# Masked causal cross-attention with residual, then a gated four-matmul feed-forward block

A Trainium2 kernel in raw Bass, and a series of changes to it. Each change is traced through the code, then its result is given.

The kernel runs four tiles of two batches each (512 tokens): layer norm, cross-attention with a causal and key mask, a residual add, a second norm, then a SiLU-gated layer, two GELU layers and a down projection. Each engine has its own program, with tile loops on sync, scalar, vector and tensor; all ordering between them comes from counting semaphores, most of whose thresholds grow with the tile index. The 22 weight pieces are copied in DRAM by `stage`, loaded into SBUF by `load_piece`, and tested by the scalar engine for non-zero low halves; gpsimd sums the tests into nine columns of `seg_flags`. The tensor engine reads one flag per segment and takes an F32R or an F32 branch, writing six rotating PSUM banks (`ring`) while two more (`att`) serve attention. During tile t's feed-forward work the engines also interleave the attention of tile t + 1.

## The inputs

The reference program's inputs, by name, type and shape:

~~~text
x: float32 [8, 256, 256]
ctx_1024: float32 [8, 256, 256]
mask_BxS2_ik1: int32 [8, 256]
L0_ffn_w1_w: float32 [1024, 256]
L0_ffn_w1_s: float32 [1024]
L0_ffn_w2_w: float32 [1024, 256]
L0_ffn_w2_s: float32 [1024]
L0_ffn_h1_w: float32 [1024, 1024]
L0_ffn_h1_s: float32 [1024]
L0_ffn_h2_w: float32 [1024, 1024]
L0_ffn_h2_s: float32 [1024]
L0_ffn_w3_w: float32 [256, 1024]
L0_ffn_w3_s: float32 [256]
~~~

## The kernel

This version passes the check below.

~~~python
from contextlib import ExitStack
import concourse.bass as bass
from concourse import mybir
F32 = mybir.dt.float32
F32R = mybir.dt.float32r
BF16 = mybir.dt.bfloat16
I32 = mybir.dt.int32
U16 = mybir.dt.uint16
ALU = mybir.AluOpType
ACT = mybir.ActivationFunctionType
RADD = bass.bass_isa.ReduceOp.add
P = 128
BATCH, SEQ, EMB, HID = 8, 256, 256, 1024
PAIR = 2
TOK = PAIR * SEQ
TILES = BATCH // PAIR
ROWS = TOK // P
EC = EMB // P
HC = HID // P
KEYS = P + SEQ
EPS = 1e-5
SCALE = float(EMB) ** -0.5
MASKED = -1.5e38
FLOOR = -1.0e37
PIECE = 1024
GU_P = 2 * EC * HID // PIECE
H_P = HC * HID // PIECE
DOWN_P = HC * EMB // PIECE
PIECES = GU_P + 2 * H_P + DOWN_P
GATE_UP_A, GATE_UP_B, HID1A, HID1B, HID1C, HID2A, HID2B, HID2C, DOWN = range(9)
HID1_CHUNKS = {HID1A: (0, 3), HID1B: (3, 5), HID1C: (5, 8)}
HID2_CHUNKS = {HID2A: (0, 3), HID2B: (3, 5), HID2C: (5, 8)}
SPANS = {GATE_UP_A: (0, GU_P // 2), GATE_UP_B: (GU_P // 2, GU_P), DOWN: (PIECES - DOWN_P, PIECES)}
SPANS.update({seg: (GU_P + a, GU_P + b) for seg, (a, b) in HID1_CHUNKS.items()})
SPANS.update({seg: (GU_P + H_P + a, GU_P + H_P + b) for seg, (a, b) in HID2_CHUNKS.items()})
RING = 6
CH = 3 * HC
def xattn_ffn(nc, x, ctx_rows_d, ctx_cols_d, mask_d, weights_d, scales_d, down_scale_d, out):
    staged_d = nc.dram_tensor("weights_staged", [PIECES, P, PIECE], F32).ap()
    x_v = x.rearrange("(t r p) d -> t p r d", p=P, r=ROWS)
    ctx_v = ctx_rows_d.rearrange("(t r p) d -> t p r d", p=P, r=ROWS)
    out_v = out.rearrange("(t r p) d -> t p r d", p=P, r=ROWS)
    stack = ExitStack()
    with stack:
        def sb(name, shape, dt=F32):
            return stack.enter_context(nc.sbuf_tensor(name, shape, dt))
        def sem(name):
            return stack.enter_context(nc.semaphore(name))
        weights = sb("weights", [P, PIECES, PIECE], F32R)
        h_hi = [sb(f"h_hi{n}", [P, HC, TOK], F32R) for n in range(2)]
        h_lo = [sb(f"h_lo{n}", [P, HC, TOK], F32R) for n in range(2)]
        xn_hi = sb("xn_hi", [P, EC, TOK], F32R)
        xn_lo = sb("xn_lo", [P, EC, TOK], F32R)
        x_in = sb("x_in", [P, ROWS, EMB])
        x_attn = sb("x_attn", [P, ROWS, EMB])
        residual = sb("residual", [P, ROWS, EMB])
        ctx_rows = sb("ctx_rows", [P, ROWS, EMB])
        ctx_cols = sb("ctx_cols", [P, EC, TOK])
        mask = sb("mask", [P, PAIR, KEYS])
        work = sb("work", [P, ROWS * EMB])
        turned = sb("turned", [P, EC * TOK])
        gate = sb("gate", [P, 2, TOK])
        act32 = sb("act32", [P, 3, TOK])
        down_scale = sb("down_scale", [P, EMB])
        scales = sb("scales", [P, 4, HC])
        ident = sb("ident", [P, P])
        tri = sb("tri", [P, P])
        scaled = sb("scaled", [P, 2, EMB])
        low_sums = sb("low_sums", [P, PIECES])
        seg_flags = sb("seg_flags", [P, len(SPANS)])
        stats = sb("stats", [P, ROWS, 6])
        mean_var = sb("mean_var", [P, ROWS, 2])
        var_eps = sb("var_eps", [P, ROWS])
        rstd = sb("rstd", [P, ROWS])
        minus_half = sb("minus_half", [P, ROWS])
        row_max = sb("row_max", [P, ROWS])
        neg_max = sb("neg_max", [P, ROWS])
        row_sum = sb("row_sum", [P, ROWS])
        zero_col = sb("zero_col", [P, 1])
        table_out = sb("table_out", [P, 2])
        inv_sum = sb("inv_sum", [P, ROWS])
        xn = work[:].rearrange("p (r d) -> p r d", r=ROWS)
        probs = work[:, 0:PAIR * KEYS].rearrange("p (b k) -> p b k", b=PAIR)
        q_cols = turned[:].rearrange("p (b c t) -> p b c t", b=PAIR, c=EC)
        test_out = scaled[:].rearrange("p n d -> p (n d)").bitcast(BF16)
        probs_t = turned[:, 0:PAIR * KEYS].rearrange("p (b k) -> p b k", b=PAIR)
        gate_scale, up_scale, h1_scale, h2_scale = (scales[:, n] for n in range(4))
        att = [stack.enter_context(nc.psum_tensor(f"att{n}", [P, 512], F32)) for n in range(2)]
        ring = [stack.enter_context(nc.psum_tensor(f"ring{n}", [P, 512], F32)) for n in range(RING)]
        staged = [sem(f"staged{n}") for n in range(PIECES)]
        loaded = [sem(f"loaded{n}") for n in range(PIECES)]
        scales_in = sem("scales_in")
        down_scale_in = sem("down_scale_in")
        x_loaded = [sem(f"x_loaded{b}") for b in range(PAIR)]
        ctx_cols_in = sem("ctx_cols_in")
        ctx_rows_in = sem("ctx_rows_in")
        mask_loaded = sem("mask_loaded")
        out_stored = sem("out_stored")
        ident_made = sem("ident_made")
        idle_made = sem("idle_made")
        tri_made = sem("tri_made")
        pool_step = sem("pool_step")
        rstd_ready = sem("rstd_ready")
        flag_ready = sem("flag_ready")
        low_summed = sem("low_summed")
        q_evacuated = sem("q_evacuated")
        probs_ready = sem("probs_ready")
        xn_hi_ready = sem("xn_hi_ready")
        residual_set = sem("residual_set")
        gate_done = sem("gate_done")
        hi_done = sem("hi_done")
        gelu_done = sem("gelu_done")
        stats_step = sem("stats_step")
        moments = sem("moments")
        xn_ready = sem("xn_ready")
        maxed = sem("maxed")
        mask_step = sem("mask_step")
        mask_made = sem("mask_made")
        neg_ready = sem("neg_ready")
        inv_ready = sem("inv_ready")
        probs_evac = [sem(f"probs_evac{b}") for b in range(PAIR)]
        x_attn_done = sem("x_attn_done")
        xn_split = sem("xn_split")
        gated = sem("gated")
        hi_made = sem("hi_made")
        split = sem("split")
        down_free = sem("down_free")
        result_done = sem("result_done")
        q_turned = sem("q_turned")
        scores_done = sem("scores_done")
        probs_turned = sem("probs_turned")
        attended = sem("attended")
        xn_turned = sem("xn_turned")
        gate_mm = sem("gate_mm")
        up_mm = sem("up_mm")
        hid_mm = sem("hid_mm")
        down_mm = sem("down_mm")
        def key_cols(q):
            return slice(0, P) if q == 0 else slice(P, KEYS)
        block = stack.enter_context(nc.Block())
        @block.sync
        def _(sp):
            def load_queries(t):
                for b in range(PAIR):
                    rows = slice(2 * b, 2 * b + 2)
                    sp.dma_start(x_in[:, rows], x_v[t][:, rows]).then_inc(x_loaded[b], 16)
            def load_keys(t):
                sp.dma_start(ctx_cols[:], ctx_cols_d[t]).then_inc(ctx_cols_in, 16)
            def load_mask(t):
                sp.dma_start(mask[:].bitcast(I32), mask_d[t].partition_broadcast(P)).then_inc(mask_loaded, 16)
            def load_values(t):
                sp.dma_start(ctx_rows[:], ctx_v[t]).then_inc(ctx_rows_in, 16)
            def load_next(t):
                sp.wait_ge(x_attn_done, ROWS * t)
                load_queries(t)
                load_keys(t)
                load_mask(t)
                load_values(t)
            def stage(n):
                sp.dma_start(staged_d[n], weights_d[n]).then_inc(staged[n], 16)
            def load_piece(n):
                sp.wait_ge(staged[n], 16)
                sp.dma_start(weights[:, n].bitcast(F32), staged_d[n]).then_inc(loaded[n], 16)
            def store(t):
                for r in range(ROWS):
                    sp.wait_ge(result_done, ROWS * t + r + 1)
                    sp.dma_start(out_v[t][:, r], residual[:, r]).then_inc(out_stored, 16)
            load_queries(0)
            load_keys(0)
            load_mask(0)
            stage(0)
            stage(1)
            load_values(0)
            load_piece(0)
            sp.dma_start(scales[:], scales_d).then_inc(scales_in, 16)
            load_piece(1)
            ahead = 2
            for n in range(2, 2 + ahead):
                stage(n)
            for n in range(2, PIECES):
                load_piece(n)
                if n + ahead < PIECES:
                    stage(n + ahead)
                if n == SPANS[HID1A][0]:
                    sp.dma_start(down_scale[:], down_scale_d.partition_broadcast(P)).then_inc(down_scale_in, 16)
                if n == SPANS[HID1B][0]:
                    sp.wait_ge(x_attn_done, ROWS)
                    load_queries(1)
                if n == SPANS[HID1C][1] - 1:
                    load_keys(1)
                    load_mask(1)
                    load_values(1)
            with sp.Fori(0, TILES - 2) as t:
                load_next(t + 2)
                store(t)
            for t in range(TILES - 2, TILES):
                store(t)
            sp.wait_ge(out_stored, 16 * ROWS * TILES)
        @block.gpsimd
        def _(pool):
            steps = [0]
            def chain(ins):
                ins.then_inc(pool_step, 1)
                steps[0] += 1
                pool.wait_ge(pool_step, steps[0])
            chain(nc.gpsimd.memset(ident[:], 0.0))
            nc.gpsimd.affine_select(out=ident[:], in_=ident[:], compare_op=ALU.not_equal, fill=1.0, base=0,
                                    pattern=[[-1, P]], channel_multiplier=1).then_inc(ident_made, 1)
            nc.gpsimd.memset(minus_half[:], -0.5).then_inc(ident_made, 1)
            chain(nc.gpsimd.memset(tri[:], 0.0))
            nc.gpsimd.affine_select(out=tri[:], in_=tri[:], compare_op=ALU.is_ge, fill=MASKED, base=0,
                                    pattern=[[-1, P]], channel_multiplier=1).then_inc(tri_made, 1)
            pool.wait_ge(ident_made, 2)
            def make_rstd(t, norm, rows=range(ROWS)):
                pool.wait_ge(moments, ROWS * (2 * t + norm) + rows[-1] + 1)
                cols = slice(rows[0], rows[-1] + 1)
                chain(nc.gpsimd.tensor_scalar(var_eps[:, cols], mean_var[:, cols, 1], 1.0, EPS, ALU.mult, ALU.add))
                nc.gpsimd.tensor_tensor(rstd[:, cols], var_eps[:, cols], minus_half[:, cols], op=ALU.pow
                                        ).then_inc(rstd_ready, len(rows))
            def combine_flag(seg):
                first, end = SPANS[seg]
                pool.wait_ge(low_summed, end)
                while end - first > 1:
                    h = (end - first) // 2
                    chain(nc.gpsimd.tensor_tensor(low_sums[:, first:first + h], low_sums[:, first:first + h],
                                                  low_sums[:, end - h:end], op=ALU.add))
                    end -= h
                nc.gpsimd.partition_all_reduce(seg_flags[:, seg:seg + 1], low_sums[:, first:first + 1], P, RADD
                                               ).then_inc(flag_ready, 1)
            make_rstd(0, 0, range(0, 2))
            make_rstd(0, 0, range(2, ROWS))
            make_rstd(0, 1, range(0, 2))
            combine_flag(GATE_UP_A)
            make_rstd(0, 1, range(2, ROWS))
            combine_flag(GATE_UP_B)
            combine_flag(HID1A)
            combine_flag(HID1B)
            make_rstd(1, 0)
            for seg in (HID1C, HID2A, HID2B, HID2C):
                combine_flag(seg)
            make_rstd(1, 1)
            combine_flag(DOWN)
            for t in range(2, TILES):
                make_rstd(t, 0)
                make_rstd(t, 1)
        @block.scalar
        def _(act):
            def test_piece(n):
                act.wait_ge(loaded[n], 16)
                if n:
                    act.wait_ge(low_summed, n)
                low = weights[:, n].bitcast(U16)[:, 0:2 * PIECE:2]
                nc.scalar.activation(test_out, low, ACT.Copy, accum_out=low_sums[:, n:n + 1]
                                     ).then_inc(low_summed, 1)
            def evacuate_q(t):
                for b in range(PAIR):
                    act.wait_ge(q_turned, PAIR * t + b + 1)
                    nc.scalar.activation(turned[:, b * 512:(b + 1) * 512], att[b][:], ACT.Copy, scale=SCALE
                                         ).then_inc(q_evacuated, 1)
            def exponentials(t):
                for n in range(ROWS):
                    b, cols = n // 2, key_cols(n % 2)
                    if n % 2 == 0:
                        act.wait_ge(neg_ready, PAIR * t + b + 1)
                    nc.scalar.activation(probs[:, b, cols], probs[:, b, cols], ACT.Exp, bias=neg_max[:, n:n + 1],
                                         accum_out=row_sum[:, n:n + 1]).then_inc(probs_ready, 1)
            def split_xn(t):
                for b in range(PAIR):
                    act.wait_ge(xn_turned, PAIR * t + b + 1)
                    nc.scalar.activation(xn_hi[:, :, b * SEQ:(b + 1) * SEQ],
                                         att[b][:].rearrange("p (c t) -> p c t", c=EC), ACT.Copy
                                         ).then_inc(xn_hi_ready, 1)
            def set_residual(t):
                act.wait_ge(x_attn_done, ROWS * (t + 1))
                if not isinstance(t, int) or t > 0:
                    act.wait_ge(out_stored, 16 * ROWS * t)
                nc.scalar.activation(residual[:], x_attn[:], ACT.Copy).then_inc(residual_set, 1)
            def hi_part(t, c):
                act.wait_ge(gated, HC * t + c + 1)
                nc.scalar.activation(h_hi[0][:, c], act32[:, c % 3], ACT.Copy).then_inc(hi_done, 1)
            def first_layer(t, tests=()):
                for c in range(HC + 1):
                    if c < HC:
                        act.wait_ge(gate_mm, HC * t + c + 1)
                        if c >= 2 or not isinstance(t, int) or t > 0:
                            act.wait_ge(gated, HC * t + c - 1)
                        nc.scalar.activation(gate[:, c % 2], ring[2 * c % RING][:], ACT.Silu,
                                             scale=gate_scale[:, c:c + 1]).then_inc(gate_done, 1)
                    if c >= 1:
                        hi_part(t, c - 1)
                    if c in (0, 2, 4) and tests:
                        test_piece(tests.pop(0))
            def gelu(t, layer, c):
                n = HC * (layer + 1) + c
                scale = (h1_scale, h2_scale)[layer]
                act.wait_ge(hid_mm, 2 * HC * t + HC * layer + c + 1)
                act.wait_ge(split, CH * t + n - 2)
                nc.scalar.activation(act32[:, n % 3], ring[(2 * HC + HC * layer + c) % RING][:], ACT.Gelu,
                                     scale=scale[:, c:c + 1]).then_inc(gelu_done, 1)
            def tile(t, tests=None, more=True):
                tests = tests or {}
                first_layer(t, tests.get("first layer", []))
                for layer in range(2):
                    for c in range(HC):
                        gelu(t, layer, c)
                        if (layer, c) == (0, 1):
                            set_residual(t)
                        for n in tests.get((layer, c), []):
                            test_piece(n)
                        if more and (layer, c) == (0, HID1_CHUNKS[HID1B][1] - 1):
                            evacuate_q(t + 1)
                        if more and (layer, c) == (0, HC - 1):
                            exponentials(t + 1)
                if more:
                    split_xn(t + 1)
                    load_table(1, ACT.Silu)
            def load_table(n, function):
                nc.scalar.activation(table_out[:, n:n + 1], zero_col[:], function)
            act.wait_ge(down_free, ROWS)
            load_table(0, ACT.Exp)
            evacuate_q(0)
            exponentials(0)
            act.wait_ge(probs_turned, PAIR)
            nc.scalar.activation(probs_t[:, 1], att[1][:, 0:KEYS], ACT.Copy).then_inc(probs_evac[1], 1)
            load_table(1, ACT.Silu)
            for n in range(*SPANS[GATE_UP_A]):
                test_piece(n)
            split_xn(0)
            for n in range(*SPANS[GATE_UP_B]):
                test_piece(n)
            act.wait_ge(scales_in, 16)
            tests = {"first layer": list(range(*SPANS[HID1A]))}
            after = ((0, 0), (0, 0), (0, 1), (0, 1), (0, 2), (0, 4), (0, 5), (0, 6),
                     (1, 0), (1, 1), (1, 2), (1, 3), (1, 3), (1, 5), (1, 6))
            for n, at in zip(range(SPANS[HID1B][0], PIECES), after, strict=True):
                tests.setdefault(at, []).append(n)
            tile(0, tests)
            with act.Fori(1, TILES - 1) as t:
                tile(t)
            tile(TILES - 1, more=False)
        @block.vector
        def _(dve):
            def norm_stats(r, src):
                nc.vector.bn_stats(out=stats[:, r], in_=src[:, r]).then_inc(stats_step, 1)
            def wait_stats(t, norm, r):
                dve.wait_ge(stats_step, ROWS * (2 * t + norm) + r + 1)
            def norm_moments(r):
                nc.vector.bn_aggr(out=mean_var[:, r], in_=stats[:, r]).then_inc(moments, 1)
            def normalise(t, norm, src, r):
                if r % 2 == 0:
                    dve.wait_ge(moments, ROWS * (2 * t + norm) + r + 2)
                    dve.wait_ge(rstd_ready, ROWS * (2 * t + norm) + (r + 2 if isinstance(t, int) and t == 0 else ROWS))
                nc.vector.tensor_scalar(xn[:, r], src[:, r], mean_var[:, r, 0:1], rstd[:, r:r + 1],
                                        ALU.subtract, ALU.mult).then_inc(xn_ready, 1)
            def make_mask(t):
                dve.wait_ge(mask_loaded, 16 * (t + 1))
                nc.vector.tensor_scalar(mask[:], mask[:].bitcast(I32), 0.0, MASKED, ALU.is_equal, ALU.mult
                                        ).then_inc(mask_step, 1)
                dve.wait_ge(mask_step, t + 1)
                for b in range(PAIR):
                    for at in (0, KEYS - P):
                        ins = nc.vector.tensor_tensor(mask[:, b, at:at + P], mask[:, b, at:at + P], tri[:],
                                                      op=ALU.add)
                ins.then_inc(mask_made, 1)
            def wait_scores(t):
                dve.wait_ge(mask_made, t + 1)
                dve.wait_ge(scores_done, PAIR * (t + 1))
            def mask_and_max(t, b):
                for n in (2 * b, 2 * b + 1):
                    cols = key_cols(n % 2)
                    nc.vector.tensor_tensor_reduce(out=probs[:, b, cols], in0=att[b][:, cols], in1=mask[:, b, cols],
                                                   scale=1.0, scalar=FLOOR, op0=ALU.add, op1=ALU.max,
                                                   accum_out=row_max[:, n:n + 1]).then_inc(maxed, 1)
                dve.wait_ge(maxed, ROWS * t + 2 * b + 2)
                nc.vector.tensor_scalar(neg_max[:, 2 * b:2 * b + 2], row_max[:, 2 * b:2 * b + 2], -1.0, None, ALU.mult
                                        ).then_inc(neg_ready, 1)
            def evacuate_probs(t, b):
                dve.wait_ge(probs_turned, PAIR * t + b + 1)
                nc.vector.tensor_copy(probs_t[:, b], att[b][:, 0:KEYS]).then_inc(probs_evac[b], 1)
            def add_attention(t, b):
                if b == 0:
                    dve.wait_ge(probs_ready, ROWS * (t + 1))
                    nc.vector.reciprocal(inv_sum[:], row_sum[:]).then_inc(inv_ready, 1)
                    dve.wait_ge(inv_ready, t + 1)
                if b == 0 and (not isinstance(t, int) or t > 0):
                    dve.wait_ge(residual_set, t)
                dve.wait_ge(attended, PAIR * t + b + 1)
                for r in (2 * b, 2 * b + 1):
                    nc.vector.scalar_tensor_tensor(out=x_attn[:, r], in0=att[b][:, (r % 2) * EMB:][:, 0:EMB],
                                                   scalar=inv_sum[:, r:r + 1], in1=x_in[:, r],
                                                   op0=ALU.mult, op1=ALU.add).then_inc(x_attn_done, 1)
            def stats_after_attention(t, b):
                for r in (2 * b, 2 * b + 1):
                    dve.wait_ge(x_attn_done, ROWS * t + r + 1)
                    norm_stats(r, x_attn)
            def moments_after_attention(t, b):
                for r in (2 * b, 2 * b + 1):
                    wait_stats(t, 1, r)
                    norm_moments(r)
            def split_xn(t, b):
                toks = slice(b * SEQ, (b + 1) * SEQ)
                dve.wait_ge(xn_hi_ready, PAIR * t + b + 1)
                nc.vector.tensor_tensor(xn_lo[:, :, toks], att[b][:].rearrange("p (c t) -> p c t", c=EC),
                                        xn_hi[:, :, toks].bitcast(F32), op=ALU.subtract).then_inc(xn_split, 1)
            def lo_part(t, n, buf, c):
                nc.vector.tensor_tensor(h_lo[buf][:, c], act32[:, n % 3], h_hi[buf][:, c].bitcast(F32),
                                        op=ALU.subtract).then_inc(split, 1)
            def first_layer(t):
                for c in range(HC + 1):
                    if c < HC:
                        dve.wait_ge(up_mm, HC * t + c + 1)
                        dve.wait_ge(gate_done, HC * t + c + 1)
                        if not isinstance(t, int) or CH * t + c - 2 > 0:
                            dve.wait_ge(split, CH * t + c - 2)
                        nc.vector.scalar_tensor_tensor(out=act32[:, c % 3], in0=ring[(2 * c + 1) % RING][:],
                                                       scalar=up_scale[:, c:c + 1], in1=gate[:, c % 2],
                                                       op0=ALU.mult, op1=ALU.mult).then_inc(gated, 1)
                    if c >= 1:
                        dve.wait_ge(hi_done, HC * t + c)
                        lo_part(t, c - 1, 0, c - 1)
            def split_hidden(t, layer, c):
                n = HC * (layer + 1) + c
                buf = (layer + 1) % 2
                dve.wait_ge(gelu_done, 2 * HC * t + HC * layer + c + 1)
                nc.vector.tensor_copy(h_hi[buf][:, c], act32[:, n % 3]).then_inc(hi_made, 1)
                dve.wait_ge(hi_made, 2 * HC * t + HC * layer + c + 1)
                lo_part(t, n, buf, c)
            def results(t):
                dve.wait_ge(down_scale_in, 16)
                dve.wait_ge(residual_set, t + 1)
                for r in range(ROWS):
                    bank = ring[(4 * HC + r) % RING]
                    dve.wait_ge(down_mm, ROWS * t + r + 1)
                    if r >= 2:
                        dve.wait_ge(result_done, ROWS * t + r - 1)
                    nc.vector.tensor_tensor(scaled[:, r % 2], bank[:, 0:EMB], down_scale[:], op=ALU.mult
                                            ).then_inc(down_free, 1)
                    dve.wait_ge(down_free, ROWS * (t + 1) + r + 1)
                    nc.vector.tensor_tensor(residual[:, r], residual[:, r], scaled[:, r % 2], op=ALU.add
                                            ).then_inc(result_done, 1)
            def tile(t, more=True):
                first_layer(t)
                for layer in range(2):
                    for c in range(HC):
                        at = (layer, c) if more else None
                        if at == (0, 1):
                            wait_stats(t + 1, 0, ROWS - 1)
                        if at == (0, HC - 1):
                            wait_scores(t + 1)
                        if at == (1, HID2_CHUNKS[HID2C][0]):
                            wait_stats(t + 1, 1, ROWS - 1)
                        split_hidden(t, layer, c)
                        if at == (0, 0):
                            for r in range(ROWS):
                                if r % 2 == 0:
                                    dve.wait_ge(x_loaded[r // 2], 16 * (t + 2))
                                norm_stats(r, x_in)
                        if at in ((0, 1), (1, HID2_CHUNKS[HID2C][0])):
                            for r in range(ROWS):
                                norm_moments(r)
                        if at == (0, 2):
                            for r in range(ROWS):
                                normalise(t + 1, 0, x_in, r)
                        if at == (0, 4):
                            make_mask(t + 1)
                        if at == (0, HC - 1):
                            for b in range(PAIR):
                                mask_and_max(t + 1, b)
                        if at == (1, HID2_CHUNKS[HID2A][1] - 1):
                            for b in range(PAIR):
                                evacuate_probs(t + 1, b)
                        if at == (1, HID2_CHUNKS[HID2B][1] - 1):
                            for b in range(PAIR):
                                add_attention(t + 1, b)
                                stats_after_attention(t + 1, b)
                        if at == (1, HID2_CHUNKS[HID2C][0] + 1):
                            for r in range(ROWS):
                                normalise(t + 1, 1, x_attn, r)
                if more:
                    for b in range(PAIR):
                        split_xn(t + 1, b)
                results(t)
            nc.vector.memset(zero_col[:], 0.0).then_inc(down_free, ROWS)
            nc.vector.memset(h_lo[0][:, 0].bitcast(F32), 0.0).then_inc(idle_made, 1)
            for b in range(PAIR):
                dve.wait_ge(x_loaded[b], 16)
                for r in (2 * b, 2 * b + 1):
                    norm_stats(r, x_in)
                for r in (2 * b, 2 * b + 1):
                    wait_stats(0, 0, r)
                    norm_moments(r)
            for r in range(ROWS):
                normalise(0, 0, x_in, r)
            dve.wait_ge(tri_made, 1)
            make_mask(0)
            dve.wait_ge(mask_made, 1)
            for b in range(PAIR):
                dve.wait_ge(scores_done, b + 1)
                mask_and_max(0, b)
            evacuate_probs(0, 0)
            for b in range(PAIR):
                add_attention(0, b)
                stats_after_attention(0, b)
                moments_after_attention(0, b)
            for r in range(ROWS):
                normalise(0, 1, x_attn, r)
            for b in range(PAIR):
                split_xn(0, b)
            dve.wait_ge(scales_in, 16)
            tile(0)
            with dve.Fori(1, TILES - 1) as t:
                tile(t)
            tile(TILES - 1, more=False)
        @block.tensor
        def _(pe):
            def turn_rows(t, norm, done):
                for b in range(PAIR):
                    for r in (2 * b, 2 * b + 1):
                        pe.wait_ge(xn_ready, ROWS * (2 * t + norm) + r + 1)
                        for c in range(EC):
                            at = c * SEQ + r % 2 * P
                            ins = nc.tensor.transpose(att[b][:, at:at + P], xn[:, r, c * P:(c + 1) * P], ident[:])
                    ins.then_inc(done, 1)
            def scores(t):
                pe.wait_ge(ctx_cols_in, 16 * (t + 1))
                for b in range(PAIR):
                    pe.wait_ge(q_evacuated, PAIR * t + b + 1)
                    for q in range(2):
                        cols = key_cols(q)
                        for c in range(EC):
                            ins = nc.tensor.matmul(att[b][:, cols], q_cols[:, b, c, q * P:(q + 1) * P],
                                                   ctx_cols[:, c, b * SEQ:b * SEQ + (q + 1) * P],
                                                   start=(c == 0), stop=(c == EC - 1))
                    ins.then_inc(scores_done, 1)
            def turn_probs(t, b):
                pe.wait_ge(probs_ready, ROWS * t + 2 * b + 2)
                for n in range(KEYS // P):
                    ins = nc.tensor.transpose(att[b][:, n * P:(n + 1) * P], probs[:, b, n * P:(n + 1) * P],
                                              ident[:])
                ins.then_inc(probs_turned, 1)
            def attend(t, b):
                if b == 0:
                    pe.wait_ge(ctx_rows_in, 16 * (t + 1))
                pe.wait_ge(probs_evac[b], t + 1)
                for q in range(2):
                    for k in range(q + 1):
                        n = k + q
                        ins = nc.tensor.matmul(att[b][:, q * EMB:(q + 1) * EMB],
                                               probs_t[:, b, n * P:(n + 1) * P], ctx_rows[:, 2 * b + k],
                                               start=(k == 0), stop=(k == q))
                ins.then_inc(attended, 1)
            def gate_and_up(t, chunks, dt):
                ahead = [c for c in chunks if c < RING // 2]
                order = [(c, b, slice(b * SEQ, (b + 1) * SEQ)) for b in range(PAIR) for c in ahead]
                order += [(c, None, slice(0, TOK)) for c in chunks if c not in ahead]
                for c, b, toks in order:
                    if c == 0:
                        pe.wait_ge(xn_split, PAIR * t + b + 1)
                    elif c in ahead and b == 0:
                        pe.wait_ge(down_free, ROWS * t + 2 * c)
                    elif b is None:
                        pe.wait_ge(gated, HC * t + c - 2)
                    for which, done in ((0, gate_mm), (1, up_mm)):
                        bank = ring[(2 * c + which) % RING]
                        for k in range(EC):
                            at = ((c % 2 * 2 + which) * EC + k) * P
                            w = weights[:, c // 2, at:at + P].bitcast(dt)
                            for part in (xn_hi, xn_lo):
                                ins = nc.tensor.matmul(bank[:, toks], w, part[:, k, toks].bitcast(dt),
                                                       start=(k == 0 and part is xn_hi),
                                                       stop=(k == EC - 1 and part is xn_lo))
                        if toks.stop == TOK:
                            ins.then_inc(done, 1)
            def hidden(t, layer, chunks, dt):
                src = layer % 2
                for c in chunks:
                    if c == 0 and layer == 0:
                        pe.wait_ge(gated, HC * t + HC - 2)
                    elif c == 0:
                        pe.wait_ge(gelu_done, 2 * HC * t + HC - RING + 1)
                    elif c >= RING:
                        pe.wait_ge(gelu_done, 2 * HC * t + HC * layer + c - RING + 1)
                    bank = ring[(2 * HC + HC * layer + c) % RING]
                    for k in range(HC):
                        if c == 0:
                            pe.wait_ge(split, CH * t + HC * layer + k + 1)
                        w = weights[:, GU_P + H_P * layer + c, k * P:(k + 1) * P].bitcast(dt)
                        for part in (h_hi[src], h_lo[src]):
                            ins = nc.tensor.matmul(bank[:], w, part[:, k].bitcast(dt),
                                                   start=(k == 0 and part is h_hi[src]),
                                                   stop=(k == HC - 1 and part is h_lo[src]))
                    ins.then_inc(hid_mm, 1)
            def down(t, dt):
                last = HC - 1
                for r, chunks in ((0, range(last)), (1, range(last)), (0, (last,)), (1, (last,)),
                                  (2, range(HC)), (3, range(HC))):
                    bank = ring[(4 * HC + r) % RING]
                    if r < 2 and chunks[0] == 0:
                        pe.wait_ge(gelu_done, 2 * HC * t + 2 * HC - RING + 1 + r)
                    for k in chunks:
                        if r == 0:
                            pe.wait_ge(split, CH * t + 2 * HC + k + 1)
                        n, at = divmod(k * EMB, PIECE)
                        w = weights[:, GU_P + 2 * H_P + n, at:at + EMB].bitcast(dt)
                        for part in (h_hi[0], h_lo[0]):
                            ins = nc.tensor.matmul(bank[:, 0:EMB], part[:, k, r * P:(r + 1) * P].bitcast(dt), w,
                                                   start=(k == 0 and part is h_hi[0]),
                                                   stop=(k == last and part is h_lo[0]))
                    if chunks[-1] == last:
                        ins.then_inc(down_mm, 1)
            def segment(seg, products):
                pe.wait_ge(flag_ready, seg + 1)
                flag = pe.value_load(seg_flags[0:1, seg:seg + 1].bitcast(I32), min_val=0, max_val=2**31 - 1)
                with pe.If(flag == 0):
                    products(F32R)
                with pe.Else():
                    products(F32)
            def tile(t, more=True):
                def hidden_segment(seg, layer, span):
                    segment(seg, lambda dt: hidden(t, layer, range(*span), dt))
                segment(GATE_UP_A, lambda dt: gate_and_up(t, range(HC // 2), dt))
                segment(GATE_UP_B, lambda dt: gate_and_up(t, range(HC // 2, HC), dt))
                hidden_segment(HID1A, 0, HID1_CHUNKS[HID1A])
                hidden_segment(HID1B, 0, HID1_CHUNKS[HID1B])
                if more:
                    turn_rows(t + 1, 0, q_turned)
                hidden_segment(HID1C, 0, HID1_CHUNKS[HID1C])
                if more:
                    scores(t + 1)
                hidden_segment(HID2A, 1, HID2_CHUNKS[HID2A])
                if more:
                    for b in range(PAIR):
                        turn_probs(t + 1, b)
                hidden_segment(HID2B, 1, HID2_CHUNKS[HID2B])
                if more:
                    for b in range(PAIR):
                        attend(t + 1, b)
                hidden_segment(HID2C, 1, HID2_CHUNKS[HID2C])
                if more:
                    turn_rows(t + 1, 1, xn_turned)
                segment(DOWN, lambda dt: down(t, dt))
            def stay_busy(n):
                for _ in range(n):
                    nc.tensor.matmul(ring[RING - 1][:], h_lo[0][:, 0, 0:P], h_lo[0][:, 0], start=True, stop=True)
            pe.wait_ge(idle_made, 1)
            stay_busy(10)
            pe.wait_ge(ident_made, 2)
            turn_rows(0, 0, q_turned)
            scores(0)
            stay_busy(2)
            turn_probs(0, 0)
            stay_busy(1)
            turn_probs(0, 1)
            for b in range(PAIR):
                attend(0, b)
            stay_busy(13)
            turn_rows(0, 1, xn_turned)
            stay_busy(2)
            with pe.Fori(0, TILES - 1) as t:
                tile(t)
            tile(TILES - 1, more=False)
def kernel(**inputs):
    import numpy as np
    import concourse.bacc as bacc
    from concourse.bass_utils import run_bass_kernel_spmd
    def chunked(w, chunks):
        w = np.asarray(w)
        return w.reshape(chunks, -1, w.shape[1] // P, P).transpose(0, 3, 2, 1)
    x = np.asarray(inputs["x"]).reshape(BATCH * SEQ, EMB)
    ctx = np.asarray(inputs["ctx_1024"])
    key_mask = np.asarray(inputs["mask_BxS2_ik1"])
    gate_up = np.stack([chunked(inputs["L0_ffn_w1_w"], HC), chunked(inputs["L0_ffn_w2_w"], HC)], axis=2)
    gate_up = gate_up.reshape(GU_P, 2, P, PIECE // 2).transpose(0, 2, 1, 3).reshape(GU_P, P, PIECE)
    hidden = [chunked(inputs[f"L0_ffn_h{n}_w"], HC).reshape(H_P, P, PIECE) for n in (1, 2)]
    down = chunked(inputs["L0_ffn_w3_w"], 1).reshape(P, DOWN_P, PIECE).transpose(1, 0, 2)
    scales = np.stack([np.asarray(inputs[f"L0_ffn_{n}_s"]).reshape(HC, P).T for n in ("w1", "w2", "h1", "h2")], axis=1)
    arrays = {
        "in_x": x,
        "in_ctx_rows": ctx.reshape(BATCH * SEQ, EMB),
        "in_ctx_cols": ctx.reshape(TILES, TOK, EC, P).transpose(0, 3, 2, 1),
        "in_mask": np.concatenate([key_mask[:, 0:P], key_mask], axis=1).reshape(TILES, PAIR * KEYS),
        "in_weights": np.concatenate([gate_up, *hidden, down]),
        "in_scales": scales,
        "in_down_scale": np.asarray(inputs["L0_ffn_w3_s"]),
    }
    arrays = {k: np.ascontiguousarray(a) for k, a in arrays.items()}
    nc = bacc.Bacc("TRN2", target_bir_lowering=False, num_devices=1)
    args = [nc.dram_tensor(k, a.shape, mybir.dt.from_np(a.dtype), kind="ExternalInput").ap() for k, a in arrays.items()]
    out = nc.dram_tensor("out_dram", (BATCH * SEQ, EMB), F32, kind="ExternalOutput").ap()
    xattn_ffn(nc, *args, out)
    results = run_bass_kernel_spmd(nc, [arrays], core_ids=[0])
    return results.results[0]["out_dram"].reshape(BATCH, SEQ, EMB)
~~~

## The check

Each version is built for the chip and then run in the instruction-level simulator with its race detector on. The run must end, and the outputs must be finite and agree with the reference within bounds. A version can fail by a data race (a PSUM bank conflict among them), a semaphore race, a deadlock, NaN or inf, wrong values, a read of memory that it has not written, or a refusal by the build. The simulator fills memory that was never written with NaN and refuses most reads of bytes that still belong to an earlier tile.

## Change 1, to the kernel above

~~~diff
--- before.py
+++ after.py
@@ -335,7 +335,7 @@
             for n, at in zip(range(SPANS[HID1B][0], PIECES), after, strict=True):
                 tests.setdefault(at, []).append(n)
             tile(0, tests)
-            with act.Fori(1, TILES - 1) as t:
+            for t in range(1, TILES - 1):
                 tile(t)
             tile(TILES - 1, more=False)
         @block.vector
@@ -508,7 +508,7 @@
                 split_xn(0, b)
             dve.wait_ge(scales_in, 16)
             tile(0)
-            with dve.Fori(1, TILES - 1) as t:
+            for t in range(1, TILES - 1):
                 tile(t)
             tile(TILES - 1, more=False)
         @block.tensor
@@ -656,7 +656,7 @@
             stay_busy(13)
             turn_rows(0, 1, xn_turned)
             stay_busy(2)
-            with pe.Fori(0, TILES - 1) as t:
+            for t in range(TILES - 1):
                 tile(t)
             tile(TILES - 1, more=False)
 def kernel(**inputs):
~~~

The change replaces the device loops over tiles on the scalar, vector and tensor engines with Python loops, so each tile is emitted separately with an integer t. Two things are to be checked: whether every wait guarded by isinstance(t, int) keeps the threshold its tile needs, and whether each value_load and pe.If in the repeated segment calls gets a register and reads its own seg_flags column.

`TILES` is 4, so the new loops give t = 1, 2 on scalar and vector and t = 0, 1, 2 on tensor. `set_residual` skips its out_stored wait only at integer 0; at t = 1, 2 it waits for out_stored 64 and 128. Scalar's `first_layer` has t > 0 and waits for gated 8t + c - 1 at every c. Vector's guard tests 24t + c - 2, which is at least 22. `add_attention` and `normalise` receive t + 1, hence 2 or 3, and keep residual_set >= that index and the `ROWS` form of rstd_ready. The tensor program has no such guard. Each threshold is the value its tile needs.

Nine segments over four tiles emit 36 `value_load` calls. Each `flag` is used only by the `pe.If` directly behind it, and `bacc.Bacc` assigns registers, so one flag is live at a time. The address `seg_flags[0:1, seg:seg + 1]` depends on seg alone. `combine_flag` writes columns 0 to 8 once each in that order, and the wait for flag_ready >= seg + 1 precedes every load, so each segment reads its own finished column.

Verdict: it passes the check.

Result: the version passed the check.

## Change 2, on top of change 1

~~~diff
--- before.py
+++ after.py
@@ -190,7 +190,7 @@
                     load_keys(1)
                     load_mask(1)
                     load_values(1)
-            with sp.Fori(0, TILES - 2) as t:
+            for t in range(TILES - 2):
                 load_next(t + 2)
                 store(t)
             for t in range(TILES - 2, TILES):
~~~

The change replaces the sync engine's device loop around load_next and store with a Python loop, so the DMAs of each tile are emitted separately. Two things are to be checked: whether load_next's wait on x_attn_done covers every reader of x_in, ctx_cols, mask and ctx_rows, and whether store(t) reaches out_stored without waiting on work that itself needs that store.

`load_next(2)` and `load_next(3)` wait for x_attn_done 8 and 12, the last `add_attention` rows of tiles 1 and 2, which the four buffers hold until then. x_in is read by `norm_stats`, `normalise` and that add; mask by `make_mask` and `mask_and_max`. All precede the final add on vector. `scores` reads ctx_cols and `attend` reads ctx_rows, and the add waits on attended. The Trainium skill's page "PSUM — Partial Sum Buffer" states that the VectorE queue is strict FIFO and that matmuls complete in program order, so the count covers every reader.

Sync now emits `load_next(2)`, `store(0)`, `load_next(3)`, `store(1)`, `store(2)`, `store(3)`. Count 8 is raised inside vector's `tile(0)`, before `results(0)`, and its one wait that could lead back to a store is residual_set >= 1, whose `set_residual(0)` skips out_stored. `store(0)` then needs result_done 1 to 4 from `results(0)`. `set_residual(1)` needs out_stored 64, four stores of 16, all issued before `load_next(3)`; count 12 follows from residual_set 2. No store waits on its own effect, and the total reaches 256.

Verdict: it passes the check.

Result: the version passed the check.

## Change 3, to the kernel above

~~~diff
--- before.py
+++ after.py
@@ -36,7 +36,6 @@
 RING = 6
 CH = 3 * HC
 def xattn_ffn(nc, x, ctx_rows_d, ctx_cols_d, mask_d, weights_d, scales_d, down_scale_d, out):
-    staged_d = nc.dram_tensor("weights_staged", [PIECES, P, PIECE], F32).ap()
     x_v = x.rearrange("(t r p) d -> t p r d", p=P, r=ROWS)
     ctx_v = ctx_rows_d.rearrange("(t r p) d -> t p r d", p=P, r=ROWS)
     out_v = out.rearrange("(t r p) d -> t p r d", p=P, r=ROWS)
@@ -46,7 +45,11 @@
             return stack.enter_context(nc.sbuf_tensor(name, shape, dt))
         def sem(name):
             return stack.enter_context(nc.semaphore(name))
-        weights = sb("weights", [P, PIECES, PIECE], F32R)
+        bytes_of_weights = 4 * PIECES * PIECE
+        weights_at = nc.sbuf_top - bytes_of_weights
+        weights_at -= weights_at % 64
+        weights_in = nc.alloc_sbuf_tensor_at("weights_in", [P, PIECES, PIECE], F32, offset=weights_at)
+        weights = nc.alloc_sbuf_tensor_at("weights", [P, PIECES, PIECE], F32R, offset=weights_at)
         h_hi = [sb(f"h_hi{n}", [P, HC, TOK], F32R) for n in range(2)]
         h_lo = [sb(f"h_lo{n}", [P, HC, TOK], F32R) for n in range(2)]
         xn_hi = sb("xn_hi", [P, EC, TOK], F32R)
@@ -87,7 +90,6 @@
         gate_scale, up_scale, h1_scale, h2_scale = (scales[:, n] for n in range(4))
         att = [stack.enter_context(nc.psum_tensor(f"att{n}", [P, 512], F32)) for n in range(2)]
         ring = [stack.enter_context(nc.psum_tensor(f"ring{n}", [P, 512], F32)) for n in range(RING)]
-        staged = [sem(f"staged{n}") for n in range(PIECES)]
         loaded = [sem(f"loaded{n}") for n in range(PIECES)]
         scales_in = sem("scales_in")
         down_scale_in = sem("down_scale_in")
@@ -137,6 +139,7 @@
         down_mm = sem("down_mm")
         def key_cols(q):
             return slice(0, P) if q == 0 else slice(P, KEYS)
+        assert nc.sbuf_bytes_remaining >= bytes_of_weights + 64
         block = stack.enter_context(nc.Block())
         @block.sync
         def _(sp):
@@ -156,11 +159,8 @@
                 load_keys(t)
                 load_mask(t)
                 load_values(t)
-            def stage(n):
-                sp.dma_start(staged_d[n], weights_d[n]).then_inc(staged[n], 16)
             def load_piece(n):
-                sp.wait_ge(staged[n], 16)
-                sp.dma_start(weights[:, n].bitcast(F32), staged_d[n]).then_inc(loaded[n], 16)
+                sp.dma_start(weights_in[:, n], weights_d[n]).then_inc(loaded[n], 16)
             def store(t):
                 for r in range(ROWS):
                     sp.wait_ge(result_done, ROWS * t + r + 1)
@@ -168,19 +168,12 @@
             load_queries(0)
             load_keys(0)
             load_mask(0)
-            stage(0)
-            stage(1)
             load_values(0)
             load_piece(0)
+            load_piece(1)
             sp.dma_start(scales[:], scales_d).then_inc(scales_in, 16)
-            load_piece(1)
-            ahead = 2
-            for n in range(2, 2 + ahead):
-                stage(n)
             for n in range(2, PIECES):
                 load_piece(n)
-                if n + ahead < PIECES:
-                    stage(n + ahead)
                 if n == SPANS[HID1A][0]:
                     sp.dma_start(down_scale[:], down_scale_d.partition_broadcast(P)).then_inc(down_scale_in, 16)
                 if n == SPANS[HID1B][0]:
@@ -249,7 +242,7 @@
                 act.wait_ge(loaded[n], 16)
                 if n:
                     act.wait_ge(low_summed, n)
-                low = weights[:, n].bitcast(U16)[:, 0:2 * PIECE:2]
+                low = weights_in[:, n].bitcast(U16)[:, 0:2 * PIECE:2]
                 nc.scalar.activation(test_out, low, ACT.Copy, accum_out=low_sums[:, n:n + 1]
                                      ).then_inc(low_summed, 1)
             def evacuate_q(t):
~~~

The change drops the staging copy through staged_d and loads weights_d straight into weights_in, an F32 tensor at the same fixed SBUF offset as the F32R tensor weights. Two things are to be checked: whether that fixed range is clear of every stack-allocated buffer, and whether the tensor engine's reads of weights see bytes loaded through weights_in, ordered by loaded, low_summed and flag_ready.

`bytes_of_weights` is 4 × 22 × 1024 = 90,112, and `weights_at` is that far below `nc.sbuf_top`, rounded down by less than 64. After the last `sb` call the assert demands 90,176 remaining bytes. The `sb` buffers total about 120,300 bytes per partition, so the stack ends under `weights_at` and the range is clear.

`load_piece` writes `weights_in[:, n]` and raises loaded[n] to 16. `test_piece` waits for that, reads weights_in and raises low_summed; `combine_flag` waits for it and raises flag_ready, which `segment` awaits. The order is complete. The reads are not: `gate_and_up` takes `w = weights[:, c // 2, at:at + P].bitcast(dt)`, and no line writes anything through weights.

The first matmul of `segment(GATE_UP_A, ...)` in tile 0 thus reads, under the name weights, bytes that still belong to the earlier tensor weights_in. `test_piece` met no such conflict because it reads through the writing name. The simulator refuses the matmul's read. On a chip the two names share addresses and the semaphores order the load, so only the simulator's ownership rule is broken.

Verdict: it reads memory that it has not written, or goes out of bounds.

Result: the version read memory that it had not written, or went out of bounds.

~~~text
RuntimeError: Attempt to read data for sbuf tensor weights_50 (id: 7) accessed memory that's potentially conflicting with
  - weights_in_49 (line 51, 
~~~

## Change 4, to the kernel above

~~~diff
--- before.py
+++ after.py
@@ -190,7 +190,7 @@
                     load_keys(1)
                     load_mask(1)
                     load_values(1)
-            with sp.Fori(0, TILES - 2) as t:
+            for t in range(TILES - 2):
                 load_next(t + 2)
                 store(t)
             for t in range(TILES - 2, TILES):
@@ -656,7 +656,7 @@
             stay_busy(13)
             turn_rows(0, 1, xn_turned)
             stay_busy(2)
-            with pe.Fori(0, TILES - 1) as t:
+            for t in range(TILES - 1):
                 tile(t)
             tile(TILES - 1, more=False)
 def kernel(**inputs):
~~~

The change unrolls the tile loops of the sync and tensor engines in Python, while the scalar and vector engines keep their Fori loops. Two things are to be checked: whether the unrolled tensor waits on gated, split and gelu_done match the counts the looping engines produce, and whether each unrolled segment can hold its value_load register and take the right pe.If branch.

Vector and scalar run `tile(0)`, a `Fori` over 1 and 2, and `tile(3)`. Per tile gated rises by 8 in `first_layer`, split by 8 + 16 = 24 = `CH`, and gelu_done by 16, so tile t starts from 8t, 24t and 16t. The tensor program with integer t = 0, 1, 2 waits in `hidden` for gated 8t + 6, split up to 24t + 16 and gelu_done from 16t + 1. In `down` it waits for gelu_done 16t + 11 and 16t + 12 and split up to 24t + 24. At t = 2 the last split wait is 72, three full tiles. Every threshold lies inside its own tile's counts.

Each `segment` call emits one `value_load` and one `pe.If`, 36 in all. The flag is used by nothing behind that `pe.If`, so the register allocation of `bacc.Bacc` holds one live flag at a time. It reads column seg, written once by `combine_flag` before flag_ready reaches seg + 1. Both branches call the same `products` and issue the same increments, so the counts do not depend on the branch taken.

Verdict: it passes the check.

Result: the version passed the check.
